# A change to a kernel

A Trainium2 kernel in raw Bass. Each change is traced through the code before it is run; then its result is given, and at the end why.

## The inputs

From the reference program:

~~~python
kernel_name = 'mk_xattn_seq_d2_seqx_r2_2a613f'
~~~

The reference program's inputs, by name, type and shape:

~~~text
x: float32 [2, 2048, 512]
ctx_1024: float32 [2, 77, 512]
mask_BxSxS2_ik0: int32 [2, 2048, 77]
L0_xattn_Wq: float32 [512, 512]
L0_xattn_bq: float32 [512]
L0_xattn_Wk: float32 [512, 512]
L0_xattn_bk: float32 [512]
L0_xattn_Wv: float32 [512, 512]
L0_xattn_bv: float32 [512]
L1_xattn_W_qkv: float32 [1536, 512]
L1_xattn_b_qkv: float32 [1536]
L1_xattn_W_o: float32 [512, 512]
L1_xattn_b_o: float32 [512]
L1_xattn_ln_gamma: float32 [512]
L1_xattn_ln_beta: float32 [512]
~~~

## The kernel

This version passes the check below. Parts that the changes do not touch are left out, as marked.

~~~python
from contextlib import ExitStack
import concourse.bass as bass
from concourse import mybir
F32 = mybir.dt.float32
F32R = mybir.dt.float32r
I32 = mybir.dt.int32
ALU = mybir.AluOpType
ACT = mybir.ActivationFunctionType
AX_X = mybir.AxisListType.X
BATCH, SEQ, DIM, KEYS = 2, 2048, 512, 77
HEADS = 16
HEAD_DIM = DIM // HEADS
P = 128
CH = DIM // P
GROUP_HEADS = P // HEAD_DIM
TILES = 4
BLOCK = TILES * P
BLOCKS = BATCH * SEQ // BLOCK
UNITS = BLOCKS * CH
GCOLS = GROUP_HEADS * KEYS
KC = 3
KROWS = -(-GCOLS // KC)
KSTART = [min(c * KROWS, GCOLS - KROWS) for c in range(KC)]
NEG = -1000000000.0
LN_EPS = 1e-05
SCALE = 1.0 / float(HEAD_DIM) ** 0.5
TURN = 2 * CH
FIRST = TURN
TURNS = 2
LOOP_END = FIRST + TURN * TURNS
SP_TURNS = 2
OUT_SHARE = [5, 5, 5, 8, 7, 8, 7, 3, 3, 3, 3, 3]
STEPS = UNITS + 2
LAST = BLOCKS - 1
def xattn_kernel(nc, xT, x, mask, ctxT, w0k, w0q, w0v, w1q, w1k, w1v, w1o, cols, rows, out):
    with ExitStack() as ctx:
        def sb(name, shape, dt=F32, stack=ctx):
            return stack.enter_context(nc.sbuf_tensor(name, shape, dt))
        def sem(name):
            return ctx.enter_context(nc.semaphore(name))
        with ExitStack() as prep:
            raw1 = sb("raw1", [P, CH, DIM], F32, prep)
            v1_h = sb("v1_h", [KEYS, BATCH, DIM], F32R, prep)
            v1_l = sb("v1_l", [KEYS, BATCH, DIM], F32R, prep)
            ctxT_sb = sb("ctxT_sb", [P, CH, BATCH * KEYS], F32, prep)
            v1T = sb("v1T", [P, CH, BATCH * KEYS], F32, prep)
            v0T = sb("v0T", [P, CH, BATCH * KEYS], F32, prep)
            raw3 = sb("raw3", [P, CH, DIM], F32, prep)
            v0o = sb("v0o", [KEYS, BATCH, DIM], F32, prep)
            raw0 = sb("raw0", [P, CH, DIM], F32, prep)
            k0T = sb("k0T", [P, CH, BATCH * KEYS], F32, prep)
            k1T = sb("k1T", [P, CH, BATCH * KEYS], F32, prep)
            bq0_wide = sb("bq0_wide", [P, CH, P], F32, prep)
            bo_sb = sb("bo_sb", [P, DIM], F32, prep)
            sb("unused", [P, 408], F32, prep)
            raw2 = sb("raw2", [P, CH, DIM], F32, prep)
        ct_h = sb("ct_h", [P, 2, CH, BLOCK], F32R)
        ct_l = sb("ct_l", [P, 2, CH, BLOCK], F32R)
        pt_h = sb("pt_h", [KROWS, KC, BLOCK], F32R)
        pt_l = sb("pt_l", [KROWS, KC, BLOCK], F32R)
        prob = sb("prob", [P, 2, TILES, GCOLS])
# ... lines 62 to 71 left out
        v0_l = sb("v0_l", [KEYS, BATCH, DIM], F32R)
        kd_h = sb("kd_h", [P, BATCH, CH, GCOLS], F32R)
        kd_l = sb("kd_l", [P, BATCH, CH, GCOLS], F32R)
        vd_h = sb("vd_h", [KROWS, BATCH, CH, KC, P], F32R)
        vd_l = sb("vd_l", [KROWS, BATCH, CH, KC, P], F32R)
        cols_sb = sb("cols_sb", [P, 6, CH])
        rows_sb = sb("rows_sb", [P, 2, DIM])
        bk1_scaled = sb("bk1_scaled", [P, CH])
        ident = sb("ident", [P, P])
        minus_half = sb("minus_half", [P, TILES])
        x_raw = sb("x_raw", [P, CH, BLOCK])
        x_h = sb("x_h", [P, CH, BLOCK], F32R)
        x_l = sb("x_l", [P, CH, BLOCK], F32R)
        mask_sb = sb("mask_sb", [P, TILES, KEYS], I32)
        n0 = sb("n0", [P, TILES, KEYS])
        m0 = sb("m0", [P, TILES, KEYS])
        e0 = sb("e0", [P, TILES, KEYS])
        stat0 = sb("stat0", [P, 3, TILES])
        p0_h = sb("p0_h", [KEYS, 2, BLOCK], F32R)
        p0_l = sb("p0_l", [KEYS, 2, BLOCK], F32R)
        q_h = sb("q_h", [P, 2, BLOCK], F32R)
        q_l = sb("q_l", [P, 2, BLOCK], F32R)
        mx = sb("mx", [P, 2, TILES, GROUP_HEADS])
        sm = sb("sm", [P, 2, TILES, GROUP_HEADS])
        rc = sb("rc", [P, 2, TILES, GROUP_HEADS])
        bn6 = sb("bn6", [P, TILES, 6])
        both = sb("both", [P, TILES, 3])
        diff = sb("diff", [P, TILES])
# ... lines 100 to 102 left out
        rs = sb("rs", [P, TILES])
        nb = sb("nb", [P, TILES])
        bank = [ctx.enter_context(nc.psum_tensor(f"bank{n}", [P, 512], F32)) for n in range(8)]
        last_out = [bank[7], bank[1], bank[2], bank[6]]
        ps_q, ps_s, ps_t, ps_pv, ps_out, ps_0 = bank[0], bank[1:3], bank[3:5], bank[5], bank[6], bank[7]
        ld_ctx, ld_cols, ld_rows = sem("ld_ctx"), sem("ld_cols"), sem("ld_rows")
        ld_w0k, ld_w0q, ld_w0v, ld_w1q = [sem("ld_w0k0"), sem("ld_w0k1")], [sem("ld_w0q0"), sem("ld_w0q1")], sem("ld_w0v"), sem("ld_w1q")
        ld_w1k, ld_w1v, ld_w1o = sem("ld_w1k"), sem("ld_w1v"), sem("ld_w1o")
        ld_xT, ld_mask, ld_bo = sem("ld_xT"), sem("ld_mask"), sem("ld_bo")
        ld_x = [sem(f"ld_x{t}") for t in range(TILES)]
        vd_placed = sem("vd_placed")
        stored = [sem(f"stored{t}") for t in range(TILES)]
        mm_k0T, mm_a0, mm_c0, mm_v0T = sem("mm_k0T"), sem("mm_a0"), sem("mm_c0"), sem("mm_v0T")
        mm_v0, mm_u, mm_k1T, mm_v1T, mm_v1 = sem("mm_v0"), sem("mm_u"), sem("mm_k1T"), sem("mm_v1T"), sem("mm_v1")
        k0T_ready, v0T_ready, k1T_ready, v1T_ready = sem("k0T_ready"), sem("v0T_ready"), sem("k1T_ready"), sem("v1T_ready")
        wq_h_ready, wo_h_ready, u_h_ready, v1_h_ready = sem("wq_h_ready"), sem("wo_h_ready"), sem("u_h_ready"), sem("v1_h_ready")
        bk1_ready = sem("bk1_ready")
        a0_ready, c0_ready, bq0_ready, u_ready, v0o_ready = sem("a0_ready"), sem("c0_ready"), sem("bq0_ready"), sem("u_ready"), sem("v0o_ready")
        v0_h_ready, v0_ready, kd_h_ready, kd_ready = sem("v0_h_ready"), sem("v0_ready"), sem("kd_h_ready"), sem("kd_ready")
        v1_ready, wq_ready, wo_ready = sem("v1_ready"), sem("wq_ready"), sem("wo_ready")
        ident_zero, ident_ready, kd_zero, vd_zero, const_ready = sem("ident_zero"), sem("ident_ready"), sem("kd_zero"), sem("vd_zero"), sem("const_ready")
        q_done, s_done, t_done, pv_done, out_done = sem("q_done"), sem("s_done"), sem("t_done"), sem("pv_done"), sem("out_done")
        l0_done, p0t_done = sem("l0_done"), sem("p0t_done")
        qh_ready, exp_done, pth_ready, cth_ready = sem("qh_ready"), sem("exp_done"), sem("pth_ready"), sem("cth_ready")
        xh_ready, exp0_done, p0h_ready, z_done = sem("xh_ready"), sem("exp0_done"), sem("p0h_ready"), sem("z_done")
        ql_ready, max_done, sum_done, rcp_done = sem("ql_ready"), sem("max_done"), sem("sum_done"), sem("rcp_done")
        ptl_ready, ctl_ready, y_done, bn_done, nb_done = sem("ptl_ready"), sem("ctl_ready"), sem("y_done"), sem("bn_done"), sem("nb_done")
        last_gamma_done, last_beta_done = sem("last_gamma_done"), sem("last_beta_done")
        both_done, diff_done, within_done, between_done, var_done = sem("both_done"), sem("diff_done"), sem("within_done"), sem("between_done"), sem("var_done")
        neg0_done, kept0_done = sem("neg0_done"), sem("kept0_done")
        add0_done, sel0_done, max0_done, sub0_done = sem("add0_done"), sem("sel0_done"), sem("max0_done"), sem("sub0_done")
        sum0_done, rcp0_done, prob0_done, p0l_ready = sem("sum0_done"), sem("rcp0_done"), sem("prob0_done"), sem("p0l_ready")
        prob_done, xl_ready = sem("prob_done"), sem("xl_ready")
        rs_done, gamma_done, beta_done = sem("rs_done"), sem("gamma_done"), sem("beta_done")
        def units(i, k):
            return TURN * i + k
        def tiles(i, k, t):
            return TILES * TURN * i + TILES * k + t
        def chunks(i, k, c):
            return KC * TURN * i + KC * k + c
        def blocks(i, b):
            return 2 * i + b
        def wait(eng, semaphore, count):
            if not (type(count) is int and count <= 0):
                eng.wait_ge(semaphore, count)
        def unit_exists(i, k):
            return type(i) is not int or 0 <= k < UNITS
        def block_exists(i, b):
            return type(i) is not int or 0 <= b < BLOCKS
        def run(eng, step):
            for k in range(FIRST):
                step(0, k)
            with eng.Fori(0, TURNS) as i:
                for k in range(FIRST, FIRST + TURN):
                    step(i, k)
            for k in range(LOOP_END, STEPS):
                step(0, k)
        def part3(a_h, a_l, b_h, b_l):
            return ((a_h, b_h), (a_l, b_h), (a_h, b_l))
        def f32(ap):
            return ap.bitcast(F32)
        def wide(ap, n):
            return ap.unsqueeze(2).to_broadcast([ap.shape[0], ap.shape[1], n])
        block = ctx.enter_context(nc.Block())
        @block.sync
        def _(sp):
            sp.dma_start(ctxT_sb[:], ctxT.rearrange("(c p) k -> p c k", p=P)).then_inc(ld_ctx, 16)
            for raw, w, loaded in ((raw0, w0k, ld_w0k), (raw1, w0q, ld_w0q)):
                for h in range(2):
                    own = slice(h * DIM // 2, (h + 1) * DIM // 2)
                    sp.dma_start(raw[:, :, own], w.rearrange("(c p) e -> p c e", p=P)[:, :, own]).then_inc(loaded[h], 16)
            sp.dma_start(x_raw[:].rearrange("p c t -> p (c t)"), xT[0, 0]).then_inc(ld_xT, 16)
            sp.dma_start(raw3[:], w0v.rearrange("(c p) e -> p c e", p=P)).then_inc(ld_w0v, 16)
            sp.dma_start(raw2[:], w1q.rearrange("(c p) e -> p c e", p=P)).then_inc(ld_w1q, 16)
            sp.wait_ge(mm_k0T, 2)
            sp.dma_start(raw0[:], w1k.rearrange("(c p) e -> p c e", p=P)).then_inc(ld_w1k, 16)
            sp.wait_ge(mm_a0, 2)
            sp.dma_start(raw1[:], w1v.rearrange("(c p) e -> p c e", p=P)).then_inc(ld_w1v, 16)
            sp.wait_ge(mm_v0T, 2)
            sp.dma_start(raw3[:], w1o.rearrange("(c p) e -> p c e", p=P)).then_inc(ld_w1o, 16)
            def next_inputs(i, b):
                if not block_exists(i, b + 1):
                    return
                j = i + (b + 1) // 2
                wait(sp, xl_ready, CH * blocks(i, b + 1))
                wait(sp, sel0_done, blocks(i, b + 1))
                sp.dma_start(x_raw[:].rearrange("p c t -> p (c t)"), xT[(b + 1) % 2, j]).then_inc(ld_xT, 16)
                sp.dma_start(mask_sb[:].rearrange("p t k -> p (t k)"), mask[(b + 1) % 2, j]).then_inc(ld_mask, 16)
            def load_rows(i, b, t):
                if not block_exists(i, b):
                    return
                wait(sp, stored[t], 16 * blocks(i, b))
                sp.dma_start(y[:, t, :], x[b % 2, TILES * (i + b // 2) + t]).then_inc(ld_x[t], 16)
            def store(i, b):
                if not block_exists(i, b):
                    return
                for t in range(TILES):
                    wait(sp, beta_done, TILES * blocks(i, b) + t + 1)
                    sp.dma_start(out[b % 2, i + b // 2, t], y[:, t, :]).then_inc(stored[t], 16)
                    if t > 0:
                        load_rows(i, b + 1, t - 1)
                load_rows(i, b + 1, TILES - 1)
            next_inputs(0, 0)
            sp.wait_ge(vd_zero, 2)
            for part, blocks_of, ready in ((v1_h, vd_h, v1_h_ready), (v1_l, vd_l, v1_ready)):
                sp.wait_ge(ready, BATCH)
                for c in range(KC):
                    done = KSTART[c] if c == 0 else KSTART[c - 1] + KROWS
                    while done < KSTART[c] + KROWS:
# ... lines 212 to 219 left out
                        done += m
            sp.wait_ge(mm_u, BATCH)
            sp.wait_ge(wq_ready, CH)
            for t in range(TILES):
                load_rows(0, 0, t)
            next_inputs(0, 1)
            with sp.Fori(0, SP_TURNS) as i:
                for b in (2, 3):
                    next_inputs(i, b)
                    store(i, b - 2)
            for b in range(2 + 2 * SP_TURNS, BLOCKS + 1):
                next_inputs(0, b)
                store(0, b - 2)
            for t, (semaphore, count) in enumerate(((beta_done, TILES * LAST + 1), (last_beta_done, 1),
                                                    (beta_done, TILES * LAST + 2), (last_beta_done, 2))):
                sp.wait_ge(semaphore, count)
                sp.dma_start(out[LAST % 2, LAST // 2, t], y[:, t, :]).then_inc(stored[t], 16)
            for t in range(TILES):
                sp.wait_ge(stored[t], 16 * BLOCKS)
        @block.gpsimd
        def _(pool):
            def x_rest(i, b, c):
                if not block_exists(i, b):
                    return
                wait(pool, xh_ready, CH * blocks(i, b) + c + 1)
                nc.gpsimd.tensor_tensor(x_l[:, c], x_raw[:, c], f32(x_h[:, c]), ALU.subtract).then_inc(xl_ready, 1)
            nc.gpsimd.memset(ident[:], 0.0).then_inc(ident_zero, 1)
            pool.wait_ge(ident_zero, 1)
            nc.gpsimd.affine_select(out=ident[:], in_=ident[:], compare_op=ALU.not_equal, fill=1.0, base=0,
                                    pattern=[[-1, P]], channel_multiplier=1).then_inc(ident_ready, 1)
            nc.gpsimd.memset(minus_half[:], -0.5).then_inc(const_ready, 1)
            for part in (kd_h, kd_l):
                nc.gpsimd.memset(f32(part[:]), 0.0).then_inc(kd_zero, 1)
            for c in range(CH):
                x_rest(0, 0, c)
            for part in (vd_h, vd_l):
                nc.gpsimd.memset(f32(part[:]), 0.0).then_inc(vd_zero, 1)
            def wo_rest(c):
                pool.wait_ge(wo_h_ready, c + 1)
                nc.gpsimd.tensor_tensor(wo_l[:, c], raw3[:, c], f32(wo_h[:, c]), ALU.subtract).then_inc(wo_ready, 1)
            def scale_probs(i, k, t):
                if not unit_exists(i, k):
                    return
                wait(pool, rcp_done, tiles(i, k, t) + 1)
                ap = prob[:, k % 2, t].rearrange("p (h k) -> p h k", k=KEYS)
                nc.gpsimd.tensor_tensor(ap, ap, wide(rc[:, k % 2, t], KEYS), ALU.mult).then_inc(prob_done, 1)
            def root(i, b, h):
                if not block_exists(i, b):
                    return
                own = slice(2 * h, 2 * h + 2)
                wait(pool, var_done, 2 * blocks(i, b) + h + 1)
                nc.gpsimd.tensor_tensor(rs[:, own], ve[:, own], minus_half[:, own], ALU.pow).then_inc(rs_done, 1)
            def affine(i, b, t):
                if not block_exists(i, b):
                    return
                m = TILES * blocks(i, b) + t
                wait(pool, z_done, m + 1)
                nc.gpsimd.tensor_tensor(y[:, t], y[:, t], rows_sb[:, 0], ALU.mult).then_inc(gamma_done, 1)
                wait(pool, gamma_done, m + 1)
                nc.gpsimd.tensor_tensor(y[:, t], y[:, t], rows_sb[:, 1], ALU.add).then_inc(beta_done, 1)
            def step(i, k):
                g, b = k % CH, k // CH
                scale_probs(i, k - 1, 3)
                if type(i) is int and k == 1:
                    wo_rest(0)
                if g == 3:
                    x_rest(i, b + 1, 2)
                    x_rest(i, b + 1, 3)
                if g == 0:
                    affine(i, b - 2, 0)
                scale_probs(i, k, 0)
                if type(i) is int and k == 1:
                    wo_rest(1)
                if g == 1:
                    affine(i, b - 2, 2)
                scale_probs(i, k, 1)
                if type(i) is int and k == 1:
                    wo_rest(2)
                if g == 3:
                    root(i, b - 1, 0)
                if g == 0:
                    root(i, b - 2, 1)
                    affine(i, b - 2, 1)
                scale_probs(i, k, 2)
                if type(i) is int and k == 1:
                    wo_rest(3)
                if g == 2:
                    x_rest(i, b + 1, 0)
                    x_rest(i, b + 1, 1)
                if g == 1:
                    affine(i, b - 2, 3)
            pool.wait_ge(ld_rows, 16)
            pool.wait_ge(const_ready, 1)
            run(pool, step)
            root(0, LAST, 0)
            root(0, LAST, 1)
            for n, t in enumerate((0, 2)):
                m = TILES * LAST
                pool.wait_ge(z_done, m + t + 1)
                nc.gpsimd.tensor_tensor(y[:, t], y[:, t], rows_sb[:, 0], ALU.mult).then_inc(gamma_done, 1)
                pool.wait_ge(gamma_done, m + n + 1)
                nc.gpsimd.tensor_tensor(y[:, t], y[:, t], rows_sb[:, 1], ALU.add).then_inc(beta_done, 1)
        @block.scalar
        def _(act):
            act.dma_start(cols_sb[:].rearrange("p a c -> p (a c)"), cols).then_inc(ld_cols, 16)
            act.dma_start(mask_sb[:].rearrange("p t k -> p (t k)"), mask[0, 0]).then_inc(ld_mask, 16)
            flat = rows.rearrange("(o n) -> o n", o=1)
            act.dma_start(bo_sb[:], flat[:, 2 * DIM:3 * DIM].to_broadcast([P, DIM])).then_inc(ld_bo, 16)
            act.dma_start(rows_sb[:].rearrange("p a d -> p (a d)"),
                          flat[:, 0:2 * DIM].to_broadcast([P, 2 * DIM])).then_inc(ld_rows, 16)
            def leave(banks, made, to, bias, ready, scale=1.0):
                for c in range(CH):
                    act.wait_ge(made, c // 2 + 1)
                    src = banks[c // 2][:, 0:2 * BATCH * KEYS].rearrange("p (e k) -> p e k", e=2)[:, c % 2]
                    nc.scalar.activation(to[:, c], src, ACT.Identity, bias=bias[:, c:c + 1], scale=scale).then_inc(ready, 1)
            def round_x(i, b, first, last):
                if not block_exists(i, b):
                    return
                wait(act, ld_xT, 16 * (blocks(i, b) + 1))
                wait(act, q_done, CH * blocks(i, b))
                for c in range(first, last):
                    nc.scalar.activation(x_h[:, c], x_raw[:, c], ACT.Copy).then_inc(xh_ready, 1)
            def exp0(i, b):
                if not block_exists(i, b):
                    return
                wait(act, sub0_done, blocks(i, b) + 1)
                wait(act, p0t_done, blocks(i, b))
                nc.scalar.activation(e0[:], m0[:], ACT.Exp).then_inc(exp0_done, 1)
            def round_p0(i, b):
                if not block_exists(i, b):
                    return
                wait(act, p0t_done, blocks(i, b) + 1)
                nc.scalar.activation(p0_h[:, b % 2], ps_0[0:KEYS, :], ACT.Copy).then_inc(p0h_ready, 1)
            def round_q(i, k):
                if not unit_exists(i, k):
                    return
                wait(act, q_done, units(i, k) + 1)
                nc.scalar.activation(q_h[:, k % 2], ps_q[:], ACT.Identity,
                                     bias=cols_sb[:, 3, k % CH:k % CH + 1]).then_inc(qh_ready, 1)
            act.wait_ge(ld_cols, 16)
            leave(bank[1:3], mm_k0T, k0T, cols_sb[:, 1], k0T_ready)
# ... lines 361 to 368 left out
            def round_u(b):
                act.wait_ge(mm_u, b + 1)
                nc.scalar.activation(u_h[:, b], bank[5 + b][0:KEYS, :], ACT.Copy).then_inc(u_h_ready, 1)
# ... lines 372 to 374 left out
            def exps(i, k, t):
                if not unit_exists(i, k):
                    return
                wait(act, max_done, tiles(i, k, t) + 1)
                for h in range(GROUP_HEADS):
                    own = slice(h * KEYS, (h + 1) * KEYS)
                    e = nc.scalar.activation(prob[:, k % 2, t, own], ps_s[t % 2][:, own], ACT.Exp, bias=mx[:, k % 2, t, h:h + 1])
                e.then_inc(exp_done, 1)
            def round_pt(i, k, c):
                if not unit_exists(i, k):
                    return
                wait(act, t_done, chunks(i, k, c) + 1)
                nc.scalar.activation(pt_h[:, c], ps_t[c % 2][0:KROWS, :], ACT.Copy).then_inc(pth_ready, 1)
            def round_ct(i, k):
                if not unit_exists(i, k):
                    return
                wait(act, pv_done, units(i, k) + 1)
                nc.scalar.activation(ct_h[:, k // CH % 2, k % CH], ps_pv[:], ACT.Copy).then_inc(cth_ready, 1)
            def normalise(i, b, t):
                if not block_exists(i, b):
                    return
                wait(act, nb_done, 2 * blocks(i, b) + t // 2 + 1)
                nc.scalar.activation(y[:, t], y[:, t], ACT.Identity, bias=nb[:, t:t + 1],
                                     scale=rs[:, t:t + 1]).then_inc(z_done, 1)
            def step(i, k):
                g, b = k % CH, k // CH
                round_pt(i, k - 2, 2)
                exps(i, k, 0)
                if type(i) is int and k == 0:
                    round_u(1)
                if g == 0:
                    normalise(i, b - 2, 1)
                if g == 3:
                    round_p0(i, b + 1)
                if g == 1:
                    normalise(i, b - 2, 2)
                exps(i, k, 1)
                round_ct(i, k - 2)
                if g == 1:
                    normalise(i, b - 2, 3)
                    exp0(i, b + 1)
                round_pt(i, k - 1, 0)
                if type(i) is int and k == 0:
                    leave(bank[5:7], mm_v1T, v1T, cols_sb[:, 5], v1T_ready)
                exps(i, k, 2)
                round_q(i, k + 1)
                if type(i) is int and k == 0:
                    for v in range(BATCH):
                        act.wait_ge(mm_v1, v + 1)
                        nc.scalar.activation(v1_h[:, v], bank[5 + v][0:KEYS, :], ACT.Copy).then_inc(v1_h_ready, 1)
                round_pt(i, k - 1, 1)
                if g == 2:
                    round_x(i, b + 1, 0, 2)
                exps(i, k, 3)
                if type(i) is int and k == 0:
                    act.wait_ge(ld_w1o, 16)
                    for c in range(CH):
                        nc.scalar.activation(wo_h[:, c], raw3[:, c], ACT.Copy).then_inc(wo_h_ready, 1)
                if g == 2:
                    round_x(i, b + 1, 2, CH)
                if g == 3:
                    normalise(i, b - 1, 0)
# ... lines 437 to 440 left out
        def _(dve):
            def layer0_scores(i, b):
# ... lines 443 to 447 left out
                nc.vector.tensor_tensor(m0[:], ps_0[:, 0:TILES * KEYS].rearrange("p (t k) -> p t k", k=KEYS),
                                        c0[:, v].unsqueeze(1).to_broadcast([P, TILES, KEYS]), ALU.add).then_inc(add0_done, 1)
                wait(dve, ld_mask, 16 * (n + 1))
                nc.vector.tensor_scalar(n0[:], mask_sb[:], 0.0, NEG, ALU.is_equal, ALU.mult).then_inc(neg0_done, 1)
                wait(dve, add0_done, n + 1)
                wait(dve, neg0_done, n + 1)
                nc.vector.scalar_tensor_tensor(out=m0[:], in0=n0[:], scalar=0.0, in1=m0[:],
                                               op0=ALU.is_equal, op1=ALU.mult).then_inc(kept0_done, 1)
                wait(dve, kept0_done, n + 1)
                nc.vector.tensor_tensor(m0[:], m0[:], n0[:], ALU.add).then_inc(sel0_done, 1)
            def layer0_shift(i, b):
                if not block_exists(i, b):
                    return
                n = blocks(i, b)
                wait(dve, sel0_done, n + 1)
                nc.vector.reduce_max(stat0[:, 0], m0[:], AX_X).then_inc(max0_done, 1)
                wait(dve, max0_done, n + 1)
                nc.vector.tensor_tensor(m0[:], m0[:], wide(stat0[:, 0], KEYS), ALU.subtract).then_inc(sub0_done, 1)
            def layer0_probs(i, b):
                if not block_exists(i, b):
                    return
                n = blocks(i, b)
                wait(dve, exp0_done, n + 1)
                nc.vector.reduce_sum(stat0[:, 1], e0[:], AX_X).then_inc(sum0_done, 1)
                wait(dve, sum0_done, n + 1)
                nc.vector.reciprocal(stat0[:, 2], stat0[:, 1]).then_inc(rcp0_done, 1)
                wait(dve, rcp0_done, n + 1)
                nc.vector.tensor_tensor(e0[:], e0[:], wide(stat0[:, 2], KEYS), ALU.mult).then_inc(prob0_done, 1)
            def p0_rest(i, b):
                if not block_exists(i, b):
                    return
                wait(dve, p0h_ready, blocks(i, b) + 1)
                nc.vector.tensor_tensor(p0_l[:, b % 2], ps_0[0:KEYS, :], f32(p0_h[:, b % 2]),
                                        ALU.subtract).then_inc(p0l_ready, 1)
            def q_rest(i, k):
                if not unit_exists(i, k):
                    return
                wait(dve, qh_ready, units(i, k) + 1)
                nc.vector.scalar_tensor_tensor(out=q_l[:, k % 2], in0=ps_q[:], scalar=cols_sb[:, 3, k % CH:k % CH + 1],
                                               in1=f32(q_h[:, k % 2]), op0=ALU.add, op1=ALU.subtract).then_inc(ql_ready, 1)
            dve.wait_ge(ld_cols, 16)
            nc.vector.tensor_copy(bq0_wide[:], wide(cols_sb[:, 0], P)).then_inc(bq0_ready, 1)
            nc.vector.tensor_scalar(bk1_scaled[:], cols_sb[:, 4], SCALE, None, ALU.mult).then_inc(bk1_ready, 1)
            for h in range(2):
                dve.wait_ge(mm_a0, h + 1)
# ... lines 493 to 496 left out
            dve.wait_ge(c0_ready, 1)
            layer0_scores(0, 0)
            layer0_shift(0, 0)
            for c in range(CH):
                dve.wait_ge(wq_h_ready, c + 1)
                nc.vector.tensor_tensor(wq_l[:, c], raw2[:, c], f32(wq_h[:, c]), ALU.subtract).then_inc(wq_ready, 1)
            layer0_probs(0, 0)
            dve.wait_ge(kd_zero, 2)
            dve.wait_ge(k1T_ready, CH)
            for h in range(GROUP_HEADS):
                own, at = slice(h * HEAD_DIM, (h + 1) * HEAD_DIM), slice(h * KEYS, (h + 1) * KEYS)
                nc.vector.tensor_copy(kd_h[own, :, :, at],
                                      k1T[own].rearrange("p c (b k) -> p b c k", b=BATCH)).then_inc(kd_h_ready, 1)
            for h in range(GROUP_HEADS):
                own, at = slice(h * HEAD_DIM, (h + 1) * HEAD_DIM), slice(h * KEYS, (h + 1) * KEYS)
                dve.wait_ge(kd_h_ready, h + 1)
                nc.vector.tensor_tensor(kd_l[own, :, :, at], k1T[own].rearrange("p c (b k) -> p b c k", b=BATCH),
                                        f32(kd_h[own, :, :, at]), ALU.subtract).then_inc(kd_ready, 1)
            def u_rest(b):
                dve.wait_ge(u_h_ready, b + 1)
                nc.vector.tensor_tensor(u_l[:, b], bank[5 + b][0:KEYS, :], f32(u_h[:, b]), ALU.subtract).then_inc(u_ready, 1)
            u_rest(0)
            p0_rest(0, 0)
            dve.wait_ge(ld_bo, 16)
            for b in range(BATCH):
                dve.wait_ge(mm_v0, b + 1)
                nc.vector.tensor_tensor(v0o[:, b], bank[3 + b][0:KEYS, :], bo_sb[0:KEYS], ALU.add).then_inc(v0o_ready, 1)
            q_rest(0, 0)
            def largest(i, k, t):
                if not unit_exists(i, k):
                    return
                wait(dve, s_done, tiles(i, k, t) + 1)
                nc.vector.reduce_max(mx[:, k % 2, t], ps_s[t % 2][:, 0:GCOLS].rearrange("p (h k) -> p h k", k=KEYS),
                                     AX_X, negate=True).then_inc(max_done, 1)
            def inverse_sums(i, k, t):
                if not unit_exists(i, k):
                    return
                wait(dve, exp_done, tiles(i, k, t) + 1)
                nc.vector.reduce_sum(sm[:, k % 2, t], prob[:, k % 2, t].rearrange("p (h k) -> p h k", k=KEYS),
                                     AX_X).then_inc(sum_done, 1)
                wait(dve, sum_done, tiles(i, k, t) + 1)
                nc.vector.reciprocal(rc[:, k % 2, t], sm[:, k % 2, t]).then_inc(rcp_done, 1)
            def pt_rest(i, k, c):
                if not unit_exists(i, k):
                    return
                wait(dve, pth_ready, chunks(i, k, c) + 1)
                nc.vector.tensor_tensor(pt_l[:, c], ps_t[c % 2][0:KROWS, :], f32(pt_h[:, c]),
                                        ALU.subtract).then_inc(ptl_ready, 1)
            def ct_rest(i, k):
                if not unit_exists(i, k):
                    return
                wait(dve, cth_ready, units(i, k) + 1)
                nc.vector.tensor_tensor(ct_l[:, k // CH % 2, k % CH], ps_pv[:], f32(ct_h[:, k // CH % 2, k % CH]),
                                        ALU.subtract).then_inc(ctl_ready, 1)
            def residual(i, b, t):
                if not block_exists(i, b):
                    return
                m = TILES * blocks(i, b) + t
                wait(dve, out_done, m + 1)
                wait(dve, ld_x[t], 16 * (blocks(i, b) + 1))
                ps = last_out[t] if type(i) is int and b == LAST else ps_out
                nc.vector.tensor_tensor(y[:, t], ps[:], y[:, t], ALU.add).then_inc(y_done, 1)
            def statistics(i, b, t):
                if not block_exists(i, b):
                    return
                m = TILES * blocks(i, b) + t
                wait(dve, y_done, m + 1)
                nc.vector.bn_stats(bn6[:, t], y[:, t]).then_inc(bn_done, 1)
            def variance(i, b, h):
                if not block_exists(i, b):
                    return
                n, own = 2 * blocks(i, b) + h, slice(2 * h, 2 * h + 2)
                wait(dve, bn_done, 2 * (n + 1))
                nc.vector.tensor_tensor(both[:, own], bn6[:, own, 0:3], bn6[:, own, 3:6], ALU.add).then_inc(both_done, 1)
                nc.vector.tensor_tensor(diff[:, own], bn6[:, own, 1], bn6[:, own, 4], ALU.subtract).then_inc(diff_done, 1)
                wait(dve, both_done, n + 1)
                nc.vector.tensor_scalar(within[:, own], both[:, own, 2], 1.0 / DIM, LN_EPS,
                                        ALU.mult, ALU.add).then_inc(within_done, 1)
                wait(dve, diff_done, n + 1)
                nc.vector.scalar_tensor_tensor(out=between[:, own], in0=diff[:, own], scalar=0.25, in1=diff[:, own],
                                               op0=ALU.mult, op1=ALU.mult).then_inc(between_done, 1)
                wait(dve, within_done, n + 1)
                wait(dve, between_done, n + 1)
                nc.vector.tensor_tensor(ve[:, own], within[:, own], between[:, own], ALU.add).then_inc(var_done, 1)
            def offset(i, b, h):
                if not block_exists(i, b):
                    return
                own = slice(2 * h, 2 * h + 2)
                wait(dve, rs_done, 2 * blocks(i, b) + h + 1)
                nc.vector.scalar_tensor_tensor(out=nb[:, own], in0=both[:, own, 1], scalar=-0.5, in1=rs[:, own],
                                               op0=ALU.mult, op1=ALU.mult).then_inc(nb_done, 1)
            def step(i, k):
                g, b = k % CH, k // CH
                largest(i, k, 0)
                if type(i) is int and k == 0:
                    u_rest(1)
                if g == 0:
                    residual(i, b - 2, 3)
                inverse_sums(i, k - 1, 3)
                pt_rest(i, k - 2, 2)
                if g == 0:
                    statistics(i, b - 2, 3)
                if g == 1:
                    layer0_scores(i, b + 1)
                largest(i, k, 1)
                if g == 2:
                    residual(i, b - 1, 1)
                inverse_sums(i, k, 0)
                if type(i) is int and k == 0:
                    for v in range(BATCH):
                        dve.wait_ge(v0o_ready, v + 1)
                        nc.vector.tensor_copy(v0_h[:, v], v0o[:, v]).then_inc(v0_h_ready, 1)
                    for v in range(BATCH):
                        dve.wait_ge(v0_h_ready, v + 1)
                        nc.vector.tensor_tensor(v0_l[:, v], v0o[:, v], f32(v0_h[:, v]), ALU.subtract).then_inc(v0_ready, 1)
                if g == 0:
                    variance(i, b - 2, 1)
                if g == 1:
                    layer0_shift(i, b + 1)
                if g == 2:
                    statistics(i, b - 1, 1)
                if g == 3:
                    p0_rest(i, b + 1)
                largest(i, k, 2)
                inverse_sums(i, k, 1)
                ct_rest(i, k - 2)
                pt_rest(i, k - 1, 0)
                if g == 1:
                    layer0_probs(i, b + 1)
                if g == 2:
                    variance(i, b - 1, 0)
                if g == 3:
                    offset(i, b - 1, 0)
                if g == 1 and b <= LAST:
                    residual(i, b - 1, 0)
                if g == 2:
                    residual(i, b - 1, 2)
                q_rest(i, k + 1)
                largest(i, k, 3)
                if type(i) is int and k == 0:
                    for v in range(BATCH):
                        dve.wait_ge(v1_h_ready, v + 1)
                        nc.vector.tensor_tensor(v1_l[:, v], bank[5 + v][0:KEYS, :], f32(v1_h[:, v]), ALU.subtract).then_inc(v1_ready, 1)
                inverse_sums(i, k, 2)
                pt_rest(i, k - 1, 1)
                if g == 0:
                    offset(i, b - 2, 1)
                if g == 1 and b <= LAST:
                    statistics(i, b - 1, 0)
                if g == 2:
                    statistics(i, b - 1, 2)
            def last_affine(t, n):
                dve.wait_ge(z_done, TILES * LAST + t + 1)
                nc.vector.tensor_tensor(y[:, t], y[:, t], rows_sb[:, 0], ALU.mult).then_inc(last_gamma_done, 1)
                dve.wait_ge(last_gamma_done, n + 1)
                nc.vector.tensor_tensor(y[:, t], y[:, t], rows_sb[:, 1], ALU.add).then_inc(last_beta_done, 1)
            run(dve, step)
            for h in range(2):
                for t in (2 * h, 2 * h + 1):
                    residual(0, LAST, t)
                if h == 1:
                    offset(0, LAST, 0)
                for t in (2 * h, 2 * h + 1):
                    statistics(0, LAST, t)
                variance(0, LAST, h)
            last_affine(1, 0)
            offset(0, LAST, 1)
            last_affine(3, 1)
        @block.tensor
        def _(pe):
            def project(banks, weights, moving, made, loaded):
                for e in range(CH):
                    if e % 2 == 0:
                        pe.wait_ge(loaded[e // 2], 16)
                    for c in range(CH):
                        mm = nc.tensor.matmul(banks[e // 2][:, (e % 2) * BATCH * KEYS:(e % 2 + 1) * BATCH * KEYS],
                                              weights[:, c, e * P:(e + 1) * P], moving[:, c],
                                              start=(c == 0), stop=(c == CH - 1))
                    if e % 2:
                        mm.then_inc(made, 1)
            def to_rows(banks, src, made):
                for b in range(BATCH):
                    for e in range(CH):
                        mm = nc.tensor.transpose(banks[b][0:KEYS, e * P:(e + 1) * P],
                                                 src[:, e, b * KEYS:(b + 1) * KEYS], ident[:])
                    mm.then_inc(made, 1)
# ... lines 683 to 694 left out
            def transpose0(i, b):
                if not block_exists(i, b):
                    return
                wait(pe, prob0_done, blocks(i, b) + 1)
                for t in range(TILES):
                    mm = nc.tensor.transpose(ps_0[0:KEYS, t * P:(t + 1) * P], e0[:, t], ident[:])
                mm.then_inc(p0t_done, 1)
            def query(i, k, first, last):
# ... lines 703 to 708 left out
                for m in range(first, last):
                    if m < 2 * CH:
                        c = m // 2
                        if g == 0 and m % 2 == 0:
                            wait(pe, xh_ready, CH * blocks(i, b) + c + 1)
                        w, v = (wq_h, wq_l)[m % 2][:, c, own], x_h[:, c]
                    elif m < 3 * CH:
                        c = m - 2 * CH
                        if g == 0:
                            wait(pe, xl_ready, CH * blocks(i, b) + c + 1)
                        w, v = wq_h[:, c, own], x_l[:, c]
                    else:
# ... lines 721 to 726 left out
            def scores(i, k, t):
                if not unit_exists(i, k):
                    return
                b, g = k // CH, k % CH
                if t == 0:
                    wait(pe, ql_ready, units(i, k) + 1)
                wait(pe, exp_done, tiles(i, k, t) - 1)
                own = slice(t * P, (t + 1) * P)
                for m, (w, v) in enumerate(part3(q_h[:, k % 2, own], q_l[:, k % 2, own], kd_h[:, b % 2, g], kd_l[:, b % 2, g])):
                    mm = nc.tensor.matmul(ps_s[t % 2][:, 0:GCOLS], w, v, start=(m == 0), stop=(m == 2))
                mm.then_inc(s_done, 1)
            def transposes(i, k, c):
                if not unit_exists(i, k):
                    return
                if c == 0:
                    wait(pe, prob_done, tiles(i, k, TILES))
                wait(pe, ptl_ready, chunks(i, k, c) - (0, 2, 1)[c])
                for t in range(TILES):
                    mm = nc.tensor.transpose(ps_t[c % 2][0:KROWS, t * P:(t + 1) * P],
                                             prob[:, k % 2, t, KSTART[c]:KSTART[c] + KROWS], ident[:])
                mm.then_inc(t_done, 1)
# ... lines 748 to 758 left out
            def output(i, b, first, last):
                if not block_exists(i, b):
                    return
                for n in range(first, last):
                    t, m = divmod(n, 3 * CH + 3)
                    own = slice(t * P, (t + 1) * P)
                    if m == 0:
                        wait(pe, y_done, TILES * blocks(i, b) + t)
                    if m < 3:
                        w, v = part3(p0_h[:, b % 2, own], p0_l[:, b % 2, own], v0_h[:, b % 2], v0_l[:, b % 2])[m]
                    else:
                        c = m // 3 - 1
                        if t == 0 and m == 3 * CH:
                            wait(pe, ctl_ready, CH * (blocks(i, b) + 1))
                        w, v = part3(ct_h[:, b % 2, c, own], ct_l[:, b % 2, c, own], wo_h[:, c], wo_l[:, c])[m % 3]
                    mm = nc.tensor.matmul(ps_out[:], w, v, start=(m == 0), stop=(m == 3 * CH + 2))
                    if m == 3 * CH + 2:
                        mm.then_inc(out_done, 1)
            def last_output(first, last, tiles_of=range(TILES)):
                wait(pe, ctl_ready, CH * LAST + last)
                for t in tiles_of:
                    own = slice(t * P, (t + 1) * P)
                    if first == 0:
                        if last_out[t] is ps_out:
                            wait(pe, y_done, TILES * LAST)
                        for m, (w, v) in enumerate(part3(p0_h[:, LAST % 2, own], p0_l[:, LAST % 2, own], v0_h[:, LAST % 2], v0_l[:, LAST % 2])):
                            nc.tensor.matmul(last_out[t][:], w, v, start=(m == 0), stop=False)
# ... lines 786 to 808 left out
            def fold(b, first, last):
                for c in range(first, last):
                    mm = nc.tensor.matmul(bank[5 + b][0:KEYS, :], v0T[:, c, b * KEYS:(b + 1) * KEYS], raw2[:, c],
                                          start=(c == 0), stop=(c == CH - 1))
                if last == CH:
                    mm.then_inc(mm_u, 1)
# ... lines 815 to 820 left out
            fold(1, 0, 2)
            pe.wait_ge(kd_ready, GROUP_HEADS)
            def step(i, k):
                g, b = k % CH, k // CH
                def part(t):
                    if type(i) is int and b == LAST + 1:
                        if g == 0:
                            last_output(0, 2, [t])
                        elif t == 0:
                            last_output(2, 3)
                    elif g == 0:
                        layer0(i, b + 1, t)
                    else:
                        s = TILES * (g - 1) + t
                        output(i, b - 1, sum(OUT_SHARE[:s]), sum(OUT_SHARE[:s + 1]))
                if type(i) is int and k == CH + 1:
                    pe.wait_ge(v0_ready, BATCH)
                    pe.wait_ge(wo_ready, CH)
                scores(i, k, 0)
                if type(i) is int and k == 0:
                    fold(1, 2, CH)
                query(i, k + 1, 0, 5)
                context(i, k - 2, 1)
                part(0)
                scores(i, k, 1)
                context(i, k - 2, 2)
                query(i, k + 1, 5, 10)
                transposes(i, k - 1, 0)
                if type(i) is int and k == 0:
                    pe.wait_ge(u_ready, BATCH)
                    project(bank[5:7], raw1, ctxT_sb, mm_v1T, [ld_w1v, ld_w1v])
                part(1)
                scores(i, k, 2)
                query(i, k + 1, 10, 15)
                transposes(i, k - 1, 1)
                part(2)
                if type(i) is int and k == 0:
                    pe.wait_ge(v1T_ready, CH)
                    to_rows(bank[5:7], v1T, mm_v1)
                scores(i, k, 3)
                transposes(i, k - 1, 2)
                if type(i) is int and k == 1:
                    pe.wait_ge(vd_placed, 16 * 12)
                context(i, k - 1, 0)
                part(3)
                if g == 2:
                    transpose0(i, b + 1)
            run(pe, step)
            last_output(3, CH)
def kernel(**inputs):
# ... lines 871 to 873 left out
    def arr(name):
        return np.asarray(inputs[name])
# ... lines 876 to 891 left out
    aps = {n[3:]: nc.dram_tensor(n, a.shape, mybir.dt.from_np(a.dtype), kind="ExternalInput").ap() for n, a in arrays.items()}
    out = nc.dram_tensor("out_0", (BATCH, SEQ, DIM), F32, kind="ExternalOutput").ap()
# ... lines 894 to 898 left out
~~~

## The check

Each version is built for the chip and then run in the instruction-level simulator with its race detector on. The run must end, and the outputs must be finite and agree with the reference within bounds. A version can fail by a data race, a semaphore race, a deadlock, NaN or inf, wrong values, a read of memory that it has not written, or a refusal by the build. The simulator fills memory that was never written with NaN and refuses most reads of bytes that still belong to an earlier tile.

## Change 1, to the kernel above

~~~diff
--- before.py
+++ after.py
@@ -47,9 +47,9 @@
             v0T = sb("v0T", [P, CH, BATCH * KEYS], F32, prep)
             raw3 = sb("raw3", [P, CH, DIM], F32, prep)
             v0o = sb("v0o", [KEYS, BATCH, DIM], F32, prep)
+            k1T = sb("k1T", [P, CH, BATCH * KEYS], F32, prep)
+            k0T = sb("k0T", [P, CH, BATCH * KEYS], F32, prep)
             raw0 = sb("raw0", [P, CH, DIM], F32, prep)
-            k0T = sb("k0T", [P, CH, BATCH * KEYS], F32, prep)
-            k1T = sb("k1T", [P, CH, BATCH * KEYS], F32, prep)
             bq0_wide = sb("bq0_wide", [P, CH, P], F32, prep)
             bo_sb = sb("bo_sb", [P, DIM], F32, prep)
             sb("unused", [P, 408], F32, prep)
@@ -80,6 +80,7 @@
         ident = sb("ident", [P, P])
         minus_half = sb("minus_half", [P, TILES])
         x_raw = sb("x_raw", [P, CH, BLOCK])
+        last_y = x_raw
         x_h = sb("x_h", [P, CH, BLOCK], F32R)
         x_l = sb("x_l", [P, CH, BLOCK], F32R)
         mask_sb = sb("mask_sb", [P, TILES, KEYS], I32)
@@ -147,6 +148,8 @@
                 eng.wait_ge(semaphore, count)
         def unit_exists(i, k):
             return type(i) is not int or 0 <= k < UNITS
+        def is_last(i, b):
+            return type(i) is int and b == LAST
         def block_exists(i, b):
             return type(i) is not int or 0 <= b < BLOCKS
         def run(eng, step):
@@ -189,7 +192,7 @@
                 sp.dma_start(x_raw[:].rearrange("p c t -> p (c t)"), xT[(b + 1) % 2, j]).then_inc(ld_xT, 16)
                 sp.dma_start(mask_sb[:].rearrange("p t k -> p (t k)"), mask[(b + 1) % 2, j]).then_inc(ld_mask, 16)
             def load_rows(i, b, t):
-                if not block_exists(i, b):
+                if not block_exists(i, b) or is_last(i, b):
                     return
                 wait(sp, stored[t], 16 * blocks(i, b))
                 sp.dma_start(y[:, t, :], x[b % 2, TILES * (i + b // 2) + t]).then_inc(ld_x[t], 16)
@@ -229,11 +232,16 @@
                     store(i, b - 2)
             for b in range(2 + 2 * SP_TURNS, BLOCKS + 1):
                 next_inputs(0, b)
+                if b == BLOCKS:
+                    sp.wait_ge(xl_ready, CH * BLOCKS)
+                    sp.wait_ge(xh_ready, CH * BLOCKS)
+                    for t in range(TILES):
+                        sp.dma_start(last_y[:, t, :], x[LAST % 2, TILES * (LAST // 2) + t]).then_inc(ld_x[t], 16)
                 store(0, b - 2)
             for t, (semaphore, count) in enumerate(((beta_done, TILES * LAST + 1), (last_beta_done, 1),
-                                                    (beta_done, TILES * LAST + 2), (last_beta_done, 2))):
+                                                    (last_beta_done, 2), (last_beta_done, 3))):
                 sp.wait_ge(semaphore, count)
-                sp.dma_start(out[LAST % 2, LAST // 2, t], y[:, t, :]).then_inc(stored[t], 16)
+                sp.dma_start(out[LAST % 2, LAST // 2, t], last_y[:, t, :]).then_inc(stored[t], 16)
             for t in range(TILES):
                 sp.wait_ge(stored[t], 16 * BLOCKS)
         @block.gpsimd
@@ -313,12 +321,11 @@
             run(pool, step)
             root(0, LAST, 0)
             root(0, LAST, 1)
-            for n, t in enumerate((0, 2)):
-                m = TILES * LAST
-                pool.wait_ge(z_done, m + t + 1)
-                nc.gpsimd.tensor_tensor(y[:, t], y[:, t], rows_sb[:, 0], ALU.mult).then_inc(gamma_done, 1)
-                pool.wait_ge(gamma_done, m + n + 1)
-                nc.gpsimd.tensor_tensor(y[:, t], y[:, t], rows_sb[:, 1], ALU.add).then_inc(beta_done, 1)
+            m = TILES * LAST
+            pool.wait_ge(z_done, m + 1)
+            nc.gpsimd.tensor_tensor(last_y[:, 0], last_y[:, 0], rows_sb[:, 0], ALU.mult).then_inc(gamma_done, 1)
+            pool.wait_ge(gamma_done, m + 1)
+            nc.gpsimd.tensor_tensor(last_y[:, 0], last_y[:, 0], rows_sb[:, 1], ALU.add).then_inc(beta_done, 1)
         @block.scalar
         def _(act):
             act.dma_start(cols_sb[:].rearrange("p a c -> p (a c)"), cols).then_inc(ld_cols, 16)
@@ -394,7 +401,8 @@
                 if not block_exists(i, b):
                     return
                 wait(act, nb_done, 2 * blocks(i, b) + t // 2 + 1)
-                nc.scalar.activation(y[:, t], y[:, t], ACT.Identity, bias=nb[:, t:t + 1],
+                rows_of = (last_y if is_last(i, b) else y)[:, t]
+                nc.scalar.activation(rows_of, rows_of, ACT.Identity, bias=nb[:, t:t + 1],
                                      scale=rs[:, t:t + 1]).then_inc(z_done, 1)
             def step(i, k):
                 g, b = k % CH, k // CH
@@ -503,25 +511,26 @@
             layer0_probs(0, 0)
             dve.wait_ge(kd_zero, 2)
             dve.wait_ge(k1T_ready, CH)
-            for h in range(GROUP_HEADS):
-                own, at = slice(h * HEAD_DIM, (h + 1) * HEAD_DIM), slice(h * KEYS, (h + 1) * KEYS)
-                nc.vector.tensor_copy(kd_h[own, :, :, at],
-                                      k1T[own].rearrange("p c (b k) -> p b c k", b=BATCH)).then_inc(kd_h_ready, 1)
-            for h in range(GROUP_HEADS):
-                own, at = slice(h * HEAD_DIM, (h + 1) * HEAD_DIM), slice(h * KEYS, (h + 1) * KEYS)
-                dve.wait_ge(kd_h_ready, h + 1)
-                nc.vector.tensor_tensor(kd_l[own, :, :, at], k1T[own].rearrange("p c (b k) -> p b c k", b=BATCH),
-                                        f32(kd_h[own, :, :, at]), ALU.subtract).then_inc(kd_ready, 1)
+            def spread_keys(b):
+                at = [(slice(h * HEAD_DIM, (h + 1) * HEAD_DIM), slice(h * KEYS, (h + 1) * KEYS)) for h in range(GROUP_HEADS)]
+                own = slice(b * KEYS, (b + 1) * KEYS)
+                for rows_of, cols_of in at:
+                    nc.vector.tensor_copy(kd_h[rows_of, b, :, cols_of], k1T[rows_of, :, own]).then_inc(kd_h_ready, 1)
+                for h, (rows_of, cols_of) in enumerate(at):
+                    dve.wait_ge(kd_h_ready, GROUP_HEADS * b + h + 1)
+                    nc.vector.tensor_tensor(kd_l[rows_of, b, :, cols_of], k1T[rows_of, :, own],
+                                            f32(kd_h[rows_of, b, :, cols_of]), ALU.subtract).then_inc(kd_ready, 1)
+            spread_keys(0)
             def u_rest(b):
                 dve.wait_ge(u_h_ready, b + 1)
                 nc.vector.tensor_tensor(u_l[:, b], bank[5 + b][0:KEYS, :], f32(u_h[:, b]), ALU.subtract).then_inc(u_ready, 1)
             u_rest(0)
             p0_rest(0, 0)
+            q_rest(0, 0)
             dve.wait_ge(ld_bo, 16)
             for b in range(BATCH):
                 dve.wait_ge(mm_v0, b + 1)
                 nc.vector.tensor_tensor(v0o[:, b], bank[3 + b][0:KEYS, :], bo_sb[0:KEYS], ALU.add).then_inc(v0o_ready, 1)
-            q_rest(0, 0)
             def largest(i, k, t):
                 if not unit_exists(i, k):
                     return
@@ -554,14 +563,14 @@
                 m = TILES * blocks(i, b) + t
                 wait(dve, out_done, m + 1)
                 wait(dve, ld_x[t], 16 * (blocks(i, b) + 1))
-                ps = last_out[t] if type(i) is int and b == LAST else ps_out
-                nc.vector.tensor_tensor(y[:, t], ps[:], y[:, t], ALU.add).then_inc(y_done, 1)
+                ps, rows_of = (last_out[t], last_y[:, t]) if is_last(i, b) else (ps_out, y[:, t])
+                nc.vector.tensor_tensor(rows_of, ps[:], rows_of, ALU.add).then_inc(y_done, 1)
             def statistics(i, b, t):
                 if not block_exists(i, b):
                     return
                 m = TILES * blocks(i, b) + t
                 wait(dve, y_done, m + 1)
-                nc.vector.bn_stats(bn6[:, t], y[:, t]).then_inc(bn_done, 1)
+                nc.vector.bn_stats(bn6[:, t], (last_y if is_last(i, b) else y)[:, t]).then_inc(bn_done, 1)
             def variance(i, b, h):
                 if not block_exists(i, b):
                     return
@@ -589,6 +598,7 @@
                 g, b = k % CH, k // CH
                 largest(i, k, 0)
                 if type(i) is int and k == 0:
+                    spread_keys(1)
                     u_rest(1)
                 if g == 0:
                     residual(i, b - 2, 3)
@@ -647,9 +657,9 @@
                     statistics(i, b - 1, 2)
             def last_affine(t, n):
                 dve.wait_ge(z_done, TILES * LAST + t + 1)
-                nc.vector.tensor_tensor(y[:, t], y[:, t], rows_sb[:, 0], ALU.mult).then_inc(last_gamma_done, 1)
+                nc.vector.tensor_tensor(last_y[:, t], last_y[:, t], rows_sb[:, 0], ALU.mult).then_inc(last_gamma_done, 1)
                 dve.wait_ge(last_gamma_done, n + 1)
-                nc.vector.tensor_tensor(y[:, t], y[:, t], rows_sb[:, 1], ALU.add).then_inc(last_beta_done, 1)
+                nc.vector.tensor_tensor(last_y[:, t], last_y[:, t], rows_sb[:, 1], ALU.add).then_inc(last_beta_done, 1)
             run(dve, step)
             for h in range(2):
                 for t in (2 * h, 2 * h + 1):
@@ -661,7 +671,8 @@
                 variance(0, LAST, h)
             last_affine(1, 0)
             offset(0, LAST, 1)
-            last_affine(3, 1)
+            last_affine(2, 1)
+            last_affine(3, 2)
         @block.tensor
         def _(pe):
             def project(banks, weights, moving, made, loaded):
@@ -833,6 +844,8 @@
                     else:
                         s = TILES * (g - 1) + t
                         output(i, b - 1, sum(OUT_SHARE[:s]), sum(OUT_SHARE[:s + 1]))
+                if type(i) is int and k == CH:
+                    pe.wait_ge(kd_ready, BATCH * GROUP_HEADS)
                 if type(i) is int and k == CH + 1:
                     pe.wait_ge(v0_ready, BATCH)
                     pe.wait_ge(wo_ready, CH)
~~~

### Trace

1. Diff in order.
 - Allocation: `k1T` and `k0T` move ahead of `raw0`; the prep total is unchanged.
 - `last_y = x_raw`: a second name for a [P, 4, 512] tensor.
 - `is_last(i, b)`: a helper.
 - `load_rows`: skips the last block (7).
 - SP tail: at `b == BLOCKS`, waits on `xl_ready` and `xh_ready`, then four loads into `last_y` on `ld_x[t]`.
 - Final stores: read `last_y`, waiting on `beta_done` 29 and `last_beta_done` 1, 2, 3.
 - Pool tail: affine for tile 0 only.
 - `normalise`, `residual`, `statistics`, `last_affine`: use `last_y` for block 7. DVE gains `last_affine(2, 1)`.
 - `spread_keys(0)` replaces the two head loops; `spread_keys(1)` goes into DVE step 0.
 - `q_rest(0, 0)` moves ahead of the `v0o` loop.
 - PE: waits on `kd_ready` 8 at k == CH.

2. Prep offsets in bytes per partition. `raw1` 0–8192, `v1_h` to 12288, `v1_l` to 16384, `ctxT_sb` to 18848, `v1T` to 21312, `v0T` to 23776, `raw3` to 31968, `v0o` to 36064. Now `k1T` 36064–38528, `k0T` to 40992, `raw0` to 49184. Later tensors on the same bytes: `ct_h` 0–16384, `ct_l` to 32768, `pt_h` to 38912, `pt_l` to 45056, `prob` to 54912. Thus `k1T` lies under `pt_h` chunks 1 and 2, `k0T` mostly under `pt_l` chunk 0, and `raw0` under `pt_l` and the even half of `prob` (45056–49984).

3. Can `exps(0, 0, t)` write `prob` over a `raw0` still being read? `raw0` last holds w1k, which PE projects into the k1T banks. `exps` waits `max_done`, which follows `s_done` from `scores(0, 0, 0)`. PE reaches the scores past `pe.wait_ge(kd_ready, GROUP_HEADS)`, and the first `kd_ready` needs `k1T_ready`, which needs the projection. That chain orders the two.

4. Can `pt_h` overwrite `k1T` before `spread_keys(1)` reads it? The first `round_pt(0, 0, c)` runs in ACT step 1 after `t_done`, and `transposes(0, 0, 0)` waits `prob_done` 4. That needs `rcp_done` 4, from `inverse_sums` issued on DVE after `spread_keys(1)`. The Trainium skill's PSUM page calls the VectorE queue strict FIFO. The reads come first. `k0T` shows no DVE reader, and its overwriters come later still.

5. `spread_keys` shapes: `kd_h[rows_of, b, :, cols_of]` is [32, 4, 77] and `k1T[rows_of, :, own]` is [32, 4, 77]. Both inputs of the subtract start at the same partition. Counts: `kd_h_ready` 1–4 for b = 0, 5–8 for b = 1, matching `GROUP_HEADS * b + h + 1`. `kd_ready` reaches 4, then 8. PE needs batch 0 for k = 0..3, covered by the wait on 4, and batch 1 from k = 4, covered by `pe.wait_ge(kd_ready, BATCH * GROUP_HEADS)` before `scores`. DVE issues the second four behind `largest(0, 0, 0)`, which needs `s_done` 1 from PE's `scores(0, 0, 0)`, and PE issues that ahead of the wait on 8, so no cycle arises.

6. `q_rest(0, 0)` now precedes the `v0o` adds, so scores may start while banks 3 and 4 are still unread. Scores write banks 1 and 2. Banks 3 and 4 are next written, in the printed code, by `transposes(0, 0, 0)` and, behind it on PE, `transposes(0, 0, 1)`; the first one's `prob_done` wait follows later DVE work. `bo_sb` at 51232–53280 lies under the odd half of `prob`, written in step 1 after `largest(0, 1, t)`. These reads are ordered. Part of the PE prologue is left out, so the exact place of the first query is not judged.

7. Last-block bytes: is `x_raw` free when `last_y` is loaded? Its printed readers are `round_x` and `x_rest`. Each gives 4 increments per block over 8 blocks, so `CH * BLOCKS` = 32 on `xh_ready` and `xl_ready` means both finished with block 7. SP has also issued the block 7 `xT` load earlier, at b = 6. The bytes are safe.

8. Now the counts on `ld_x[t]`. Blocks 0..6 load into `y`, one increment of 16 each, so block 6 brings it from 96 to 112. The new load brings it to 128. Previously each load waited `stored[t]` at `16 * blocks(i, b)`, so the preceding block's rows had been consumed and stored before the next increment could start. `is_last` removes that wait for block 7. Does a new wait replace it?

9. SP tail by hand, `range(6, 9)`.
 - b = 6: `next_inputs(0, 6)` loads block 7 of xT; `store(0, 4)` also issues the loads of block 5.
 - b = 7: `next_inputs` returns; `store(0, 5)` stores block 5 and issues `load_rows(0, 6, t)` for t = 0..3, each after `stored[t]` reaches 96. The last thing issued is the load of block 6, tile 3, `ld_x[3]` 96 → 112.
 - b = 8: `sp.wait_ge(xl_ready, 32)` and `sp.wait_ge(xh_ready, 32)`, then four loads on `ld_x[0..3]`, 112 → 128, and only then `store(0, 6)`.

10. Do those two waits imply that the block 6 rows have landed? `x_rest(0, 7, c)` runs on Pool at k = 26 and 27 (b = 6, g = 2 and 3). Block 5's affine runs at k = 28 and 29 (`affine(i, b - 2, ...)` with b = 7), and its stores and the block 6 loads come after that. So both waits are already met when SP gets there, and they follow from events before the block 6 loads were even issued. No `ld_x` or `y_done` wait stands on SP between them.

11. The reader is `residual(0, 6, t)` on DVE: `wait(dve, ld_x[t], 16 * (blocks(i, b) + 1))` is 112. For t = 3, SP issues the block 6 load and, a few instructions later, the block 7 load, both on `ld_x[3]`. Each adds one increment per DMA engine, and the engines finish independently. The DMA page says completion is not FIFO per issuing engine, and that with two DMAs in flight on one semaphore a wait can pass before the earlier has landed because the later one's early increments fill the count. So 112 can be reached by, say, 15 increments of block 6 and one of block 7, with part of `y[:, 3]` still stale. Tiles 0..2 have the same shape, with somewhat more time between the loads.

12. Could the DVE wait be ordered before the new increments? It could only if SP waited on something after `residual(0, 6, t)`, and the first such wait is in `store(0, 6)`, behind the new loads.

13. Remaining tail: Pool takes tile 0 (`gamma_done` 29, `beta_done` 29); DVE takes tiles 1, 2, 3 with `last_beta_done` 1, 2, 3 in order, matching the stores. `last_affine(2, 1)` needs `z_done` 31, whose `nb_done` comes from `offset(0, LAST, 1)` just ahead of it. ACT's closing lines are left out. No space growth.

14. Weighing: the prep reordering, key split and tail counts close. The fault is the wait of 112 on `ld_x[t]`, which increments of two unordered DMAs can meet. It holds in the code's order on every schedule; actual stale data would need unlucky timing. A semaphore race is the expected report.

Verdict before the run: it fails with a semaphore race (chance of passing: 6 in 100).

### Result

The version failed with a semaphore race.

~~~text
SemaphoreRace: DVE (I-3308) waits for semaphore $117 ld_x2 >= 112, which can be met by SP (I-325) (incremented it to 112) and also by SP (I-332) (incremented it to 128): on hardware the wait may pass after either.
~~~

## Trying a fix

Steps 8 to 12 of the trace found this fault: I-3308 is the wait of `residual(0, 6, 2)` for `ld_x2 >= 112`, I-325 the block 6 load, I-332 the new load into `last_y`. A repair must order the second load after the first has landed; a wait on SP needs no new semaphore.

~~~diff
--- before.py
+++ after.py
@@ -237,4 +237,5 @@
                     sp.wait_ge(xh_ready, CH * BLOCKS)
                     for t in range(TILES):
+                        sp.wait_ge(ld_x[t], 16 * LAST)
                         sp.dma_start(last_y[:, t, :], x[LAST % 2, TILES * (LAST // 2) + t]).then_inc(ld_x[t], 16)
                 store(0, b - 2)
~~~

`LAST` is 7, so SP waits for 112 on each `ld_x[t]` before the increment towards 128 can start. That increment is then ordered after those that the DVE wait counts, for all four tiles. SP has already issued the block 6 loads, so the added waits bring no deadlock, and no counts or bytes change. What remains is a hidden fault in the reused prep bytes or in the tail of ACT, part of which is left out. Chance of passing: 88 in 100.

The patched version passed the check.

The pass confirms that ordering block 7's load on SP after the counted increments is enough (not run on a chip). The patch cures the fault and keeps the change. It gives up the overlap of the block 6 loads with the `last_y` loads; a semaphore of block 7's own would keep it. So "must" before the diff is too strict: a separate semaphore, or an order after DVE's wait of 112, would also remove the race. For tile 0 the wait adds nothing needed, as that tile was already ordered.

## Why change 1 failed

An increment is safe for a wait when it is ordered after the wait or after the increments that the wait counts. The Trainium skill's DMA page gives the reason: two DMAs in flight can fill each other's count. Before the change, the `stored[t]` wait at 112 in `load_rows` protected these lines. A chip could be harmed: the add might be released while part of `y[:, 2]` is stale (not run).

The trace in hindsight. The forecast was right. Steps 8 to 10 decided it, with step 11 as far as it speaks of tiles 2 and 3.

Step 11, "Tiles 0..2 have the same shape", is false for tiles 0 and 1, and for tile 0 so is step 12's "the first such wait is in `store(0, 6)`". `residual(0, 6, 0)` sits on DVE at k = 29 before `inverse_sums(0, 29, 2)`. Pool's `scale_probs(0, 29, 2)` needs that, and `affine(0, 5, 3)` follows it, so SP's `stored[3]` wait at 96 orders tile 0. No such chain covers tile 2, which the message names.

Steps 6 and 13 touch left-out lines and say so. The same prep order and key split stand in the patched version, so its pass supports steps 2 to 6.

To carry over. When a change drops the wait that stood before a DMA which increments a shared semaphore, check that the new increment is still ordered after the reader's wait or after the increments which that wait counts; otherwise wait for the earlier load first, or give the new load its own semaphore.
